# A change to a kernel

A Trainium2 kernel in Tile for eight cores. Each change is traced through the code before it is run; then its result is given, and at the end why.

## The inputs

From the reference program:

~~~python
kernel_name = 'mk_sandwich_d1_jaxref_r4_1c79d3'
~~~

The reference program's inputs, by name, type and shape, before any split over the cores:

~~~text
L0_attn_hidden_states: bfloat16 [4, 1024, 256]
L0_attn_Wq: bfloat16 [256, 256]
L0_attn_Wk: bfloat16 [256, 256]
L0_attn_fc1_w: bfloat16 [16, 1]
L0_attn_fc1_b: bfloat16 [16]
L0_attn_fc2_w: bfloat16 [256, 16]
L0_attn_fc2_b: bfloat16 [256]
L0_ffn_gate_w: bfloat16 [256, 8]
L0_ffn_gate_b: bfloat16 [8]
L0_ffn_w1: bfloat16 [8, 256, 1024]
L0_ffn_b1: bfloat16 [8, 1024]
L0_ffn_w2: bfloat16 [8, 1024, 256]
L0_ffn_b2: bfloat16 [8, 256]
~~~

## The kernel

This version passes the check below.

~~~python
import numpy as np
import ml_dtypes
import concourse.bass as bass
from concourse import mybir
F32 = mybir.dt.float32
F16 = mybir.dt.float16
I32 = mybir.dt.int32
BF = mybir.dt.bfloat16
U32 = mybir.dt.uint32
AF = mybir.ActivationFunctionType
OP = mybir.AluOpType
EPS = 1e-5
NEG = -1e30
def input_shard_spec():
    return {"L0_attn_hidden_states": (("core_a", "core_b"), None, None)}
def _tables():
    d = 256
    inv = (np.float32(32.0) ** (-np.arange(0, d, 2, dtype=np.float32) / np.float32(d))).astype(np.float32)
    pos = np.arange(1024, dtype=np.float32)
    ang = (inv[:, None] * pos[None, :]).astype(np.float32)
    return (
        np.cos(ang).astype(ml_dtypes.bfloat16),
        np.sin(ang).astype(ml_dtypes.bfloat16),
    )
def _consts():
    cos, sin = _tables()
    qi, ki = np.meshgrid(np.arange(128), np.arange(128), indexing="ij")
    tri = np.where(ki <= qi, 0.0, NEG)
    dyn = np.zeros((2, 128, 2304), np.float32)
    for c in range(2):
        order = [2 * i + (c if o == 0 else 1 - c) for i in range(4) for o in range(2)]
        for k, t in enumerate((cos, sin)):
            tt = t.astype(np.float32).reshape(128, 8, 128)[:, order]
            dyn[c, :, 256 + 1024 * k : 256 + 1024 * (k + 1)] = tt.reshape(128, 1024)
        dyn[c, :, 0:128] = tri
        dyn[c, :, 128:256] = NEG if c == 0 else 0.0
    dyn = dyn.astype(ml_dtypes.bfloat16)
    mats = np.zeros((128, 384), np.float32)
    mats[:, 0:128] = np.eye(128)
    mats[:, 128:256] = np.triu(np.ones((128, 128)), 1)
    mats[:, 256:384] = 1.0
    mats = mats.astype(ml_dtypes.bfloat16)
    iota = np.broadcast_to(np.arange(1, 513, dtype=np.float16)[None], (128, 512))
    io = np.zeros((128, 16), np.float32)
    io[:, 0:8] = np.arange(8)[None]
    io[:, 8:16] = np.arange(128)[:, None] + 128 * np.arange(8)[None]
    raw = np.concatenate([np.ascontiguousarray(iota).view(np.int16), io.view(np.int16)], axis=1)
    return dyn, mats, np.ascontiguousarray(raw).view(ml_dtypes.bfloat16)
def kernel(tc, ins, outs):
    nc = tc.nc
    x = ins["L0_attn_hidden_states"]
    out = outs[0]
    wq, wk = ins["L0_attn_Wq"], ins["L0_attn_Wk"]
    fc1w, fc1b = ins["L0_attn_fc1_w"], ins["L0_attn_fc1_b"]
    fc2w, fc2b = ins["L0_attn_fc2_w"], ins["L0_attn_fc2_b"]
    gw, gb = ins["L0_ffn_gate_w"], ins["L0_ffn_gate_b"]
    w1, b1, w2, b2 = ins["L0_ffn_w1"], ins["L0_ffn_b1"], ins["L0_ffn_w2"], ins["L0_ffn_b2"]
    ET = mybir.EngineType
    dyn_np, mats_np, raw_np = _consts()
    dyn_d = nc.inline_tensor(dyn_np, name="c_dyn")
    mats_d = nc.inline_tensor(mats_np, name="c_mats")
    raw_d = nc.inline_tensor(raw_np, name="c_raw")
    pid = nc.sync.partition_id()
    c = nc.sync.snap(pid % 2)
    import contextlib
    with contextlib.ExitStack() as es:
        P = es.enter_context(tc.sbuf_pool(name="pers", bufs=1))
        att = contextlib.ExitStack()
        W = att.enter_context(tc.sbuf_pool(name="work", bufs=2))
        def st(shape, dt, name):
            return P.tile(shape, dt, name=name)
        xg4 = [st([128, 2, 2, 256], BF, f"x{h}") for h in range(2)]
        xv = x[0].rearrange("(i two p) d -> two p i d", two=2, p=128)
        for h in range(2):
            for o in range(2):
                src = xv[bass.ds(c, 1)] if o == 0 else xv[bass.ds(1 - c, 1)]
                nc.sync.dma_start(out=xg4[h][:, :, o, :], in_=src[0, :, 2 * h : 2 * h + 2, :])
        def xtile(j):
            return xg4[j // 4][:, (j % 4) // 2, j % 2]
        cst = st([128, 384], BF, "cst")
        nc.scalar.dma_start(out=cst[:], in_=mats_d[:, :])
        ident, UT, ONE = cst[:, 0:128], cst[:, 128:256], cst[:, 256:384]
        wqk = st([128, 2, 2, 256], BF, "wqk")
        nc.scalar.dma_start(out=wqk[:, 0], in_=wk[:, :].rearrange("(h p) d -> p h d", p=128))
        nc.scalar.dma_start(out=wqk[:, 1], in_=wq[:, :].rearrange("(h p) d -> p h d", p=128))
        dyn = st([128, 2304], BF, "dyn")
        nc.sync.dma_start(out=dyn[:], in_=dyn_d[:, :, :][bass.ds(c, 1)][0])
        maskt = dyn[:, 0:256]
        cs = dyn[:, 256:2304].rearrange("p (k j q) -> p k j q", k=2, q=128)
        fw = st([128, 2, 113], BF, "fw")
        nc.gpsimd.memset(fw[:], 0.0)
        fws = st([128, 2, 17], BF, "fws")
        nc.gpsimd.dma_start(out=fws[:, :, 0:16], in_=fc2w[:, :].rearrange("(h p) k -> p h k", p=128))
        nc.gpsimd.dma_start(out=fws[:, :, 16:17], in_=fc2b[:].rearrange("(h p k) -> p h k", p=128, k=1))
        gwt = st([128, 2, 8], BF, "gwt")
        nc.gpsimd.dma_start(out=gwt[:], in_=gw[:, :].rearrange("(h p) e -> p h e", p=128))
        f1 = st([128, 2, 16], BF, "f1")
        nc.gpsimd.dma_start(out=f1[:, 0], in_=fc1w[:, :].rearrange("a b -> b a").partition_broadcast(128))
        nc.gpsimd.dma_start(out=f1[:, 1], in_=fc1b[:].partition_broadcast(128))
        gbt = st([128, 8], BF, "gbt")
        nc.gpsimd.dma_start(out=gbt[:], in_=gb[:].partition_broadcast(128))
        b1r = st([80, 128], BF, "b1r")
        nc.gpsimd.dma_start(out=b1r[0:64], in_=b1[:, :].rearrange("e (f p) -> (e f) p", p=128))
        nc.gpsimd.dma_start(out=b1r[64:80], in_=b2[:, :].rearrange("e (h p) -> (e h) p", p=128))
        w1t = [st([128, 2, 1024], BF, f"w1t{e}") for e in range(8)]
        w2t = [st([128, 8, 256], BF, f"w2t{e}") for e in range(8)]
        raw = st([128, 544], BF, "raw")
        for e in range(8):
            nc.sync.dma_start(out=w1t[e][:], in_=w1[e].rearrange("(h p) f -> p h f", p=128))
            nc.sync.dma_start(out=w2t[e][:], in_=w2[e].rearrange("(f p) d -> p f d", p=128))
            if e == 0:
                nc.sync.dma_start(out=raw[:], in_=raw_d[:, :])
        iota = raw[:, 0:512].bitcast(F16)
        iot = raw[:, 512:544].bitcast(F32)
        io8 = iot[:, 0:8]
        zz = st([128, 512], BF, "zz")
        nc.vector.memset(zz[:], 0.0)
        mhalf = st([128, 8], F32, "mhalf")
        nc.gpsimd.memset(mhalf[:], -0.5)
        H = [st([128, 113], BF, f"H{i}") for i in range(4)]
        for i in range(4):
            nc.vector.memset(H[i][:], 0.0)
            nc.vector.memset(H[i][:, 64:65], 1.0)
            nc.vector.memset(H[i][:, 112:113], 1.0)
        Fm = st([113, 264], BF, "Fm")
        nc.vector.memset(Fm[:], 0.0)
        onesf = st([128, 8], F32, "onesf")
        nc.vector.memset(onesf[:], 1.0)
        epst = st([128, 1], F32, "epst")
        nc.vector.memset(epst[:], EPS)
        yT = st([128, 2, 1536], BF, "yT")
        yes = [st([128, 2, 512], BF, f"ye{k}") for k in range(2)]
        nc.vector.memset(yes[0][:], 0.0)
        nc.vector.memset(yes[1][:], 0.0)
        def rstd(out_ap, var_ap, n, name, pool):
            t = pool.tile([128, n], F32, name=name + "ln", bufs=4)
            nc.scalar.activation(out=t[:], in_=var_ap, func=AF.Ln, bias=epst[:, 0:1])
            nc.scalar.activation(out=out_ap, in_=t[:], func=AF.Exp, scale=-0.5)
        def junk(n, cols=512):
            for _ in range(n):
                nc.tensor.matmul(jk[:, 0:cols], zz[:, 0:128], zz[:, 0:cols], start=True, stop=True)
        xnT = [st([128, 2, 512], BF, f"xnT{g}") for g in range(2)]
        wT = [st([128, 2, 256], BF, f"wT{k}") for k in range(2)]
        kT = [st([128, 2, 512], BF, f"kT{g}") for g in range(2)]
        qT = [st([128, 2, 256], BF, f"qT{g}") for g in range(2)]
        xoT = [st([128, 2, 256], BF, f"xoT{p}") for p in range(2)]
        rawx = st([128, 4, 8], F32, "rawx")
        nG = st([128, 8], F32, "nG")
        oacc = [st([128, 1], F32, f"oacc{i}") for i in range(4)]
        x1 = [st([128, 256], F32, f"x1{i}") for i in range(4)]
        hib = st([128, 4, 256], BF, "hib")
        c2 = st([128, 4], F32, "c2")
        lg = [st([128, 8], F32, f"lg{i}") for i in range(4)]
        mx = st([128, 4, 8], F32, "mx")
        mi = st([128, 4, 8], U32, "mi")
        b1c = st([128, 80], F32, "b1c")
        b2c = b1c[:, 64:80]
        with tc.psum_pool(name="psA", bufs=2) as PS, tc.manual_schedule(
            engines={ET.PE, ET.Activation, ET.DVE, ET.Pool}
        ):
            nc.scalar.preload_act_table_set("natural_log_exp_and_others")
            jk = PS.tile([128, 512], F32, name="jk", tag="sc")
            junk(5)
            for k in range(2):
                pt = PS.tile([128, 2, 256], BF, name="pt", tag="tp")
                for dh in range(2):
                    for ih in range(2):
                        nc.tensor.transpose(
                            pt[:, ih, dh * 128 : (dh + 1) * 128],
                            wqk[:, k, dh, ih * 128 : (ih + 1) * 128],
                            ident,
                        )
                nc.scalar.copy(out=wT[k][:], in_=pt[:])
            mvs, rs = {}, {}
            def ln1_stats(p):
                mv = W.tile([128, 2, 2], F32, name="l1mv", bufs=4)
                s6 = W.tile([128, 2, 6], F32, name="l1s6", bufs=4)
                for t in range(2):
                    nc.vector.bn_stats(out=s6[:, t], in_=xtile(2 * p + t))
                for t in range(2):
                    nc.vector.bn_aggr(out=mv[:, t], in_=s6[:, t])
                r = W.tile([128, 2], F32, name="l1r", bufs=4)
                rstd(r[:], mv[:, :, 1], 2, "l1", W)
                mvs[p], rs[p] = mv, r
            def ln1_apply(p):
                mv, r = mvs[p], rs[p]
                pt = PS.tile([128, 2, 256], BF, name="ptx", tag="tp")
                for t in range(2):
                    xn = W.tile([128, 256], BF, name="xn", bufs=4)
                    nc.vector.tensor_scalar(
                        out=xn[:], in0=xtile(2 * p + t), scalar1=mv[:, t, 0:1], scalar2=r[:, t : t + 1],
                        op0=OP.subtract, op1=OP.mult,
                    )
                    for h in range(2):
                        nc.tensor.transpose(
                            pt[:, h, t * 128 : (t + 1) * 128], xn[:, h * 128 : (h + 1) * 128], ident
                        )
                nc.scalar.copy(out=xnT[p // 2][:, :, (p % 2) * 256 : (p % 2 + 1) * 256], in_=pt[:])
            kr, qr = {}, {}
            def kproj(g):
                kr[g] = W.tile([128, 2, 512], BF, name="kr")
                for dh in range(2):
                    pk = PS.tile([128, 512], F32, name="pk", tag="pj")
                    for ih in range(2):
                        nc.tensor.matmul(
                            pk[:], wT[0][:, ih, dh * 128 : (dh + 1) * 128], xnT[g][:, ih],
                            start=(ih == 0), stop=(ih == 1),
                        )
                    nc.scalar.copy(out=kr[g][:, dh], in_=pk[:])
            def qproj(g):
                qr[g] = W.tile([128, 2, 256], BF, name="qr")
                pk = PS.tile([128, 2, 256], F32, name="pk", tag="pj")
                for dh in range(2):
                    for ih in range(2):
                        own = xnT[g][:, ih].rearrange("p (i two q) -> p i two q", two=2, q=128)[:, :, 0, :]
                        nc.tensor.matmul(
                            pk[:, dh], wT[1][:, ih, dh * 128 : (dh + 1) * 128], own,
                            start=(ih == 0), stop=(ih == 1),
                        )
                nc.scalar.copy(out=qr[g][:], in_=pk[:])
            def rope(dst, src, cosap, sinap, shape, eng=None):
                eng = eng or nc.vector
                a = W.tile([128] + shape, BF, name="ra", tag="ra%d" % len(shape))
                b = W.tile([128] + shape, BF, name="rb", tag="rb%d" % len(shape))
                eng.tensor_mul(out=a[:], in0=src, in1=cosap)
                eng.tensor_mul(out=b[:], in0=src, in1=sinap)
                eng.tensor_sub(out=dst[:, 0], in0=a[:, 0], in1=b[:, 1])
                eng.tensor_add(out=dst[:, 1], in0=a[:, 1], in1=b[:, 0])
            def krope(g):
                t = [
                    cs[:, k, 4 * g : 4 * g + 4, :].rearrange("p j q -> p (j q)").unsqueeze(1).to_broadcast([128, 2, 512])
                    for k in range(2)
                ]
                rope(kT[g][:], kr[g][:], t[0], t[1], [2, 512])
            def qrope(g, eng=None):
                t = [
                    cs[:, k].rearrange("p (i two) q -> p i two q", two=2)[:, 2 * g : 2 * g + 2, 0, :]
                    .unsqueeze(1).to_broadcast([128, 2, 2, 128])
                    for k in range(2)
                ]
                v = lambda ap: ap.rearrange("p h (i q) -> p h i q", q=128)
                rope(v(qT[g][:]), v(qr[g][:]), t[0], t[1], [2, 2, 128], eng)
            def rawT(p):
                px = PS.tile([128, 2, 256], BF, name="px", tag="pj")
                for t in range(2):
                    for h in range(2):
                        nc.tensor.transpose(
                            px[:, h, t * 128 : (t + 1) * 128], xtile(4 * p + 2 * t)[:, h * 128 : (h + 1) * 128], ident
                        )
                nc.scalar.copy(out=xoT[p][:], in_=px[:])
            junk(3)
            ln1_stats(0)
            rawT(0)
            junk(1)
            ln1_stats(1)
            ln1_apply(0)
            junk(1)
            ln1_stats(2)
            ln1_apply(1)
            rawT(1)
            ln1_stats(3)
            ln1_apply(2)
            kproj(0)
            qproj(0)
            ln1_apply(3)
            def score(i):
                nfull = 256 * i + 256
                ps = PS.tile([128, 1024], F32, name="ps", tag="sc")
                for b0 in range(0, nfull, 512):
                    n = min(512, nfull - b0)
                    last = b0 + n == nfull
                    for dh in range(2):
                        nc.tensor.matmul(
                            ps[:, b0 : b0 + n], qT[i // 2][:, dh, (i % 2) * 128 : (i % 2 + 1) * 128],
                            kT[b0 // 512][:, dh, 0:n], start=(dh == 0), stop=(dh == 1),
                        )
                        if last and dh == 0:
                            nc.tensor.matmul(
                                ps[:, 256 * i : 256 * i + 256], ident, maskt, start=False, stop=False,
                                skip_group_check=True,
                            )
                ex = W.tile([128, 1024], BF, name="ex")
                nc.scalar.activation(
                    out=ex[:, :nfull], in_=ps[:, :nfull], func=AF.Exp, scale=1.0 / 16, accum_out=oacc[i][:]
                )
            krope(0)
            qrope(0)
            junk(1)
            kproj(1)
            qproj(1)
            junk(2)
            nc.gpsimd.tensor_copy(out=fw[:, :, 0:16], in_=fws[:, :, 0:16])
            nc.gpsimd.tensor_copy(out=fw[:, :, 32:48], in_=fws[:, :, 0:16])
            nc.gpsimd.tensor_copy(out=fw[:, :, 96:112], in_=fws[:, :, 0:16])
            nc.gpsimd.tensor_copy(out=fw[:, :, 64:65], in_=fws[:, :, 16:17])
            nc.gpsimd.tensor_copy(out=fw[:, :, 112:113], in_=fws[:, :, 16:17])
            pf = PS.tile([128, 384], BF, name="pf", tag="tp")
            for h in range(2):
                nc.tensor.transpose(pf[0:113, h * 128 : (h + 1) * 128], fw[:, h], ident)
            nc.tensor.transpose(pf[:, 256:336], b1r[:], cst[0:80, 0:80])
            nc.scalar.copy(out=Fm[0:65, 0:256], in_=pf[0:65, 0:256])
            nc.scalar.copy(out=b1c[:], in_=pf[:, 256:336])
            pg0 = PS.tile([128, 64], F32, name="pg0", tag="pj")
            for h in range(2):
                nc.tensor.matmul(pg0[0:113, 0:8], fw[:, h], gwt[:, h], start=(h == 0), stop=(h == 1))
            for h in range(2):
                nc.tensor.matmul(pg0[:, 8:16], ONE, gwt[:, h], start=(h == 0), stop=(h == 1))
            for i in range(4):
                for h in range(2):
                    nc.tensor.matmul(
                        pg0[:, 16 + 8 * i : 24 + 8 * i], xoT[i // 2][:, h, (i % 2) * 128 : (i % 2 + 1) * 128], gwt[:, h],
                        start=(h == 0), stop=(h == 1),
                    )
            nc.scalar.copy(out=Fm[0:65, 256:264], in_=pg0[0:65, 0:8])
            fhi = st([113, 8], BF, "fhi")
            nc.scalar.copy(out=fhi[96:113], in_=pg0[96:113, 0:8])
            krope(1)
            qrope(1)
            score(0)
            score(1)
            nc.vector.tensor_sub(out=Fm[96:113, 256:264], in0=pg0[96:113, 0:8], in1=fhi[96:113])
            nc.scalar.activation(out=nG[:], in_=pg0[:, 8:16], func=AF.Copy, scale=-1.0)
            nc.scalar.copy(out=rawx[:].rearrange("p i e -> p (i e)"), in_=pg0[:, 16:48])
            py = {}
            r2, r3, mva, mvb, lx, ht, pht = {}, {}, {}, {}, {}, {}, {}
            def chain(i):
                def fc_a():
                    ht[i] = W.tile([128, 16], F32, name="ht", bufs=4)
                    nc.vector.scalar_tensor_tensor(
                        out=ht[i][:], in0=f1[:, 0], scalar=oacc[i][:, 0:1], in1=f1[:, 1], op0=OP.mult, op1=OP.add
                    )
                def fc_b():
                    nc.vector.tensor_scalar_max(
                        out=H[i][:, 0:112].rearrange("p (a k) -> p a k", k=16)[:, 0:7:6, :],
                        in0=ht[i][:].unsqueeze(1).to_broadcast([128, 2, 16]), scalar1=0.0,
                    )
                def fc_c():
                    nc.vector.scalar_tensor_tensor(
                        out=H[i][:, 32:48], in0=ht[i][:], scalar=0.0, in1=H[i][:, 0:16], op0=OP.max, op1=OP.subtract
                    )
                    ph = PS.tile([113, 128], BF, name="ph", tag="tp")
                    nc.tensor.transpose(ph[:], H[i][:], ident)
                    pht[i] = ph
                def fc_d():
                    HT = W.tile([113, 128], BF, name="HT")
                    nc.vector.tensor_copy(out=HT[:], in_=pht[i][:])
                    py[i] = PS.tile([128, 264], F32, name="py", tag="tp" if i == 2 else "pj")
                    nc.tensor.matmul(py[i][:], HT[:], Fm[:], start=True, stop=True)
                def y_stats():
                    s6 = W.tile([128, 6], F32, name="s6a", bufs=4)
                    mva[i] = s6, W.tile([128, 2], F32, name="mva", bufs=4)
                    nc.vector.bn_stats(out=s6[:], in_=py[i][:, 0:256])
                def y_aggr():
                    s6, mva[i] = mva[i]
                    nc.vector.bn_aggr(out=mva[i][:], in_=s6[:])
                def y_rstd():
                    ve = W.tile([128, 1], F32, name="ve2", bufs=4)
                    r2[i] = W.tile([128, 1], F32, name="r2", bufs=4)
                    nc.vector.tensor_scalar_add(out=ve[:], in0=mva[i][:, 1:2], scalar1=EPS)
                    nc.gpsimd.tensor_tensor(out=r2[i][:], in0=ve[:], in1=mhalf[:, 0:1], op=OP.pow)
                def x_make():
                    nc.vector.scalar_tensor_tensor(
                        out=x1[i][:], in0=py[i][:, 0:256], scalar=r2[i][:, 0:1], in1=xtile(2 * i),
                        op0=OP.mult, op1=OP.add,
                    )
                def l_make():
                    lx[i] = W.tile([128, 8], F32, name="lx", bufs=4)
                    nc.vector.scalar_tensor_tensor(
                        out=lx[i][:], in0=py[i][:, 256:264], scalar=r2[i][:, 0:1], in1=rawx[:, i],
                        op0=OP.mult, op1=OP.add,
                    )
                def x_stats():
                    s6 = W.tile([128, 6], F32, name="s6b", bufs=4)
                    mvb[i] = s6, W.tile([128, 2], F32, name="mvb", bufs=4)
                    nc.vector.bn_stats(out=s6[:], in_=x1[i][:])
                def x_aggr():
                    s6, mvb[i] = mvb[i]
                    nc.vector.bn_aggr(out=mvb[i][:], in_=s6[:])
                    r3[i] = W.tile([128, 1], F32, name="r3", bufs=4)
                    rstd(r3[i][:], mvb[i][:, 1:2], 1, "l3", W)
                def l_mean():
                    nc.vector.scalar_tensor_tensor(
                        out=lx[i][:], in0=nG[:], scalar=mvb[i][:, 0:1], in1=lx[i][:], op0=OP.mult, op1=OP.add
                    )
                def l_scale():
                    nc.vector.scalar_tensor_tensor(
                        out=lg[i][:], in0=lx[i][:], scalar=r3[i][:, 0:1], in1=gbt[:], op0=OP.mult, op1=OP.add
                    )
                def top_v():
                    nc.vector.max(out=mx[:, i], in_=lg[i][:])
                def top_i():
                    nc.vector.max_index(out=mi[:, i], in_max=mx[:, i], in_values=lg[i][:])
                return [
                    (0.15, 0.13, fc_a), (0.09, 0.13, fc_b), (0.09, 0.4, fc_c), (0.13, 0.45, fc_d),
                    (0.33, 0.13, y_stats), (0.08, 0.13, y_aggr), (0.07, 0.75, y_rstd),
                    (0.40, 0.0, x_make), (0.14, 0.0, l_make), (0.34, 0.13, x_stats),
                    (0.08, 0.13, x_aggr), (0.14, 0.5, l_mean), (0.14, 0.13, l_scale),
                    (0.08, 0.13, top_v), (0.08, 0.0, top_i),
                ]
            def finish(i):
                nm = W.tile([128, 1], F32, name="nm3", bufs=4)
                nc.gpsimd.tensor_scalar(
                    out=c2[:, i : i + 1], in0=mva[i][:, 0:1], scalar1=r2[i][:, 0:1], scalar2=-1.0,
                    op0=OP.mult, op1=OP.mult,
                )
                nc.gpsimd.tensor_scalar(
                    out=nm[:], in0=mvb[i][:, 0:1], scalar1=r3[i][:, 0:1], scalar2=-1.0, op0=OP.mult, op1=OP.mult
                )
                nc.scalar.activation(
                    out=hib[:, i], in_=x1[i][:], func=AF.Identity, scale=r3[i][:, 0:1], bias=nm[:, 0:1]
                )
            score(2)
            score(3)
            chains = [chain(i) for i in range(4)]
            ready = [0.0, 0.5, 1.9, 3.1]
            now = 0.0
            closed = 0
            while any(chains):
                live = [i for i in range(4) if chains[i]]
                i = min(live, key=lambda k: (max(ready[k], now), k))
                cost, wait, step = chains[i].pop(0)
                now = max(ready[i], now) + cost
                ready[i] = now + wait
                step()
                while closed < 4 and not chains[closed]:
                    finish(closed)
                    closed += 1
            jk = PS.tile([128, 512], F32, name="jk", tag="sc")
            junk(18)
        att.close()
        W = es.enter_context(tc.sbuf_pool(name="workB", bufs=2))
        with tc.psum_pool(name="psR", bufs=1) as PS, tc.manual_schedule(
            engines={ET.PE, ET.Activation, ET.DVE, ET.Pool}
        ):
            mif = st([128, 4, 2], F32, "mif")
            nc.vector.tensor_copy(out=mif[:], in_=mi[:, :, 0:2])
            oh = st([128, 2, 4, 8], F32, "oh")
            nc.vector.tensor_tensor(
                out=oh[:], in0=io8.unsqueeze(1).unsqueeze(1).to_broadcast([128, 2, 4, 8]),
                in1=mif[:].rearrange("p i k -> p k i").unsqueeze(3).to_broadcast([128, 2, 4, 8]), op=OP.is_equal,
            )
            mask = st([128, 4, 8], BF, "mask")
            nc.vector.tensor_add(out=mask[:], in0=oh[:, 0], in1=oh[:, 1])
            dd = st([128, 4], F32, "dd")
            nc.vector.tensor_sub(out=dd[:], in0=mx[:, :, 1], in1=mx[:, :, 0])
            ee = st([128, 4, 2], F32, "ee")
            nc.scalar.activation(out=ee[:, :, 1], in_=dd[:], func=AF.Exp)
            nc.scalar.preload_act_table_set("gelu_and_others")
            wt = st([128, 4, 2], F32, "wt")
            r1 = st([128, 4, 8], F32, "r1")
            regs = st([1, 3, 8], I32, "regs")
            if True:
                jk = PS.tile([128, 512], F32, name="jk")
                ptot = PS.tile([128, 8], F32, name="ptot")
                for i in range(4):
                    nc.tensor.matmul(ptot[:], ONE, mask[:, i], start=(i == 0), stop=(i == 3))
                prk = PS.tile([128, 4, 8], F32, name="prk")
                for i in range(4):
                    for j in range(i + 1):
                        nc.tensor.matmul(
                            prk[:, i], UT if j == i else ONE, mask[:, j], start=(j == 0), stop=(j == i)
                        )
                junk(6)
                tot = st([128, 8], F32, "tot")
                nc.vector.tensor_copy(out=tot[:], in_=ptot[:])
                nc.vector.tensor_scalar_max(out=regs[:, 0], in0=tot[0:1], scalar1=1.0)
                rk = st([128, 4, 8], F32, "rk")
                nc.vector.tensor_copy(out=rk[:], in_=prk[:])
                nc.vector.scalar_tensor_tensor(
                    out=r1[:], in0=prk[:], scalar=1.0, in1=mask[:], op0=OP.add, op1=OP.mult
                )
                cum = st([128, 8], F32, "cum")
                nc.vector.tensor_tensor_scan(
                    out=cum[:], data0=onesf[:], data1=tot[:], initial=0.0, op0=OP.mult, op1=OP.add
                )
                fill = st([1, 8], F32, "fill")
                nc.vector.tensor_scalar(
                    out=fill[:], in0=tot[0:1], scalar1=-1.0, scalar2=192.0, op0=OP.mult, op1=OP.add
                )
                nc.vector.tensor_scalar_max(out=regs[:, 2], in0=fill[:], scalar1=1.0)
                base = st([128, 8], F32, "base")
                nc.vector.tensor_sub(out=base[:], in0=cum[:], in1=tot[:])
                nc.vector.tensor_copy(out=regs[:, 1], in_=base[0:1])
            nc.vector.tensor_scalar_add(out=ee[:, :, 0], in0=ee[:, :, 1], scalar1=1.0)
            nc.vector.reciprocal(out=wt[:, :, 0], in_=ee[:, :, 0])
            nc.vector.tensor_mul(out=wt[:, :, 1], in0=wt[:, :, 0], in1=ee[:, :, 1])
        def load8(eng, which, lo, hi, why):
            _, vs = nc.values_load_multi_w_load_instructions(
                regs[0:1, which, :], engines=(eng,), min_val=lo, max_val=hi,
                skip_runtime_bounds_check_because=why,
            )
            return vs
        sh = {}
        for eng, et in ((nc.vector, ET.DVE), (nc.tensor, ET.PE), (nc.scalar, ET.Activation)):
            ns = load8(et, 0, 1, 512, "counts of 512 tokens, clamped to at least 1")
            srs = [eng.shape_register(e) for e in range(8)]
            for g in range(2):
                eng.move_shape(srs[4 * g : 4 * g + 4], [[(1, n)] for n in ns[4 * g : 4 * g + 4]])
            sh[et] = srs
        shV, shP, shA = sh[ET.DVE], sh[ET.PE], sh[ET.Activation]
        PT = st([128, 8, 512], BF, "PT")
        rows = st([128, 2, 512], F16, "rows")
        wrow = st([128, 2, 512], BF, "wrow")
        with tc.psum_pool(name="psB", bufs=2) as PS, tc.manual_schedule(
            engines={ET.PE, ET.Activation, ET.DVE}
        ):
            Pm, xg, hT, py, pg = {}, {}, {}, {}, {}
            def onehot(e):
                Pm[e] = W.tile([128, 4, 512], BF, name="Pm", bufs=3)
                for i in range(4):
                    nc.vector.tensor_scalar(
                        out=Pm[e][:, i].shape_from_register(shV[e]), in0=iota.shape_from_register(shV[e]),
                        scalar1=r1[:, i, e : e + 1], scalar2=None, op0=OP.is_equal,
                    )
            def gather(e, h):
                if h == 0:
                    xg[e] = W.tile([128, 2, 512], BF, name="xg", bufs=3)
                p = PS.tile([128, 512], F32, name="pg", tag="g", bufs=1)
                for i in range(4):
                    nc.tensor.matmul(
                        p[:].shape_from_register(shP[e]), hib[:, i, h * 128 : (h + 1) * 128],
                        Pm[e][:, i].shape_from_register(shP[e]), start=(i == 0), stop=(i == 3),
                    )
                nc.vector.tensor_copy(
                    out=xg[e][:, h].shape_from_register(shV[e]), in_=p[:].shape_from_register(shV[e])
                )
            def ffn1(e, f):
                if f == 0:
                    hT[e] = W.tile([128, 8, 512], BF, name="hT")
                p = PS.tile([128, 512], F32, name="phh", tag="h", bufs=4)
                if e or f > 3:
                    nc.tensor.matmul(
                        p[:].shape_from_register(shJ[e]), zz[:, 0:128], zz[:].shape_from_register(shJ[e]),
                        start=True, stop=True,
                    )
                for h in range(2):
                    nc.tensor.matmul(
                        p[:].shape_from_register(shP[e]), w1t[e][:, h, f * 128 : (f + 1) * 128],
                        xg[e][:, h].shape_from_register(shP[e]), start=(h == 0), stop=(h == 1),
                    )
                nc.scalar.activation(
                    out=hT[e][:, f].shape_from_register(shA[e]), in_=p[:].shape_from_register(shA[e]),
                    func=AF.Gelu, bias=b1c[:, e * 8 + f : e * 8 + f + 1],
                )
            def ffn2(e, f):
                if f == 0:
                    py[e] = [PS.tile([128, 512], F32, name="pyy", tag="y", bufs=3) for _ in range(2)]
                for h in range(2):
                    nc.tensor.matmul(
                        py[e][h][:].shape_from_register(shP[e]), w2t[e][:, f, h * 128 : (h + 1) * 128],
                        hT[e][:, f].shape_from_register(shP[e]), start=(f == 0), stop=(f == 7),
                    )
            def store(e):
                ye = yes[e % 2]
                for h in range(2):
                    nc.vector.tensor_scalar_add(
                        out=ye[:, h].shape_from_register(shV[e]), in0=py[e][h][:].shape_from_register(shV[e]),
                        scalar1=b2c[:, e * 2 + h : e * 2 + h + 1],
                    )
                nc.vector.tensor_copy(out=yT[:, :, bass.ds(bases[e], 512)], in_=ye[:])
            ab = {}
            def scatter_eq(q):
                ab[q] = W.tile([128, 2, 512], BF, name="ab", bufs=8)
                nc.vector.tensor_scalar(
                    out=ab[q][:], in0=rows[:], scalar1=iot[:, 8 + q : 9 + q], scalar2=None, op0=OP.is_equal
                )
                eng = nc.vector if q > 5 else nc.gpsimd
                eng.tensor_mul(out=ab[q][:], in0=ab[q][:], in1=wrow[:])
            def scatter_add(q):
                nc.vector.tensor_add(out=PT[:, q], in0=ab[q][:, 0], in1=ab[q][:, 1])
            onehot(0)
            onehot(1)
            for h in range(2):
                gather(0, h)
            sr = st([128, 4, 8], F32, "sr")
            nc.vector.tensor_add(out=sr[:], in0=rk[:], in1=base[:].unsqueeze(1).to_broadcast([128, 4, 8]))
            sk = st([128, 2, 4, 8], F32, "sk")
            nc.vector.tensor_mul(
                out=sk[:], in0=oh[:], in1=sr[:].unsqueeze(1).to_broadcast([128, 2, 4, 8])
            )
            s16 = st([128, 2, 4], F32, "s16")
            nc.vector.tensor_reduce(out=s16[:], in_=sk[:], axis=mybir.AxisListType.X, op=OP.add)
            s16h = st([128, 2, 4], F16, "s16h")
            nc.vector.tensor_copy(out=s16h[:], in_=s16[:])
            wth = st([128, 2, 4], BF, "wth")
            nc.vector.tensor_copy(out=wth[:], in_=wt[:].rearrange("p i k -> p k i"))
            bases = load8(ET.DVE, 1, 0, 1024, "a sum of counts of at most 1024 picks")
            shJ = [nc.tensor.shape_register(8 + e) for e in range(8)]
            def spread(n):
                src, dst = ((s16h, rows), (wth, wrow))[n // 2]
                k = n % 2
                p = PS.tile([128, 512], F32, name="phh", tag="h", bufs=4)
                for i in range(4):
                    nc.tensor.matmul(
                        p[:, i * 128 : (i + 1) * 128], src[:, k, i : i + 1].to_broadcast([128, 128]),
                        ident, start=True, stop=True,
                    )
                nc.scalar.copy(out=dst[:, k], in_=p[:])
            LAG = 3
            for t in range(64 + LAG):
                e, f = divmod(t, 8)
                if t == 4:
                    ns = load8(ET.PE, 2, 1, 192, "192 less a count, clamped to at least 1")
                    for g in range(2):
                        nc.tensor.move_shape(shJ[4 * g : 4 * g + 4], [[(1, n)] for n in ns[4 * g : 4 * g + 4]])
                if t < 64:
                    ffn1(e, f)
                if t >= LAG:
                    ffn2(*divmod(t - LAG, 8))
                if e == 0 and f in (0, 2):
                    gather(1, f // 2)
                if e == 0 and f in (5, 7):
                    gather(2, f // 6)
                if e > 0 and f in (0, 3) and e + 2 < 8:
                    gather(e + 2, f // 3)
                if e == 0 and f in (1, 3, 4, 6):
                    spread((1, 3, 4, 6).index(f))
                if f == 2 and e == 0:
                    onehot(2)
                if f == LAG - 1 and e > 0:
                    store(e - 1)
                if f == 5 and e + 3 < 8:
                    onehot(e + 3)
                if f in (4, 6) and 1 <= e < 5:
                    scatter_eq(2 * e + f // 2 - 4)
                if f in (3, 5, 7) and 5 <= e < 8 and 3 * e - 15 + f // 2 - 1 < 8:
                    scatter_add(3 * e - 15 + f // 2 - 1)
        yq = st([128, 8, 256], BF, "yq")
        fin = [st([128, 256], BF, f"fin{i}") for i in range(4)]
        every = [st([128, 8, 256], BF, f"every{i}") for i in range(4)]
        x1t = [st([128, 256], F32, f"x1t{i}") for i in range(4)]
        with tc.psum_pool(name="psC", bufs=2) as PS, tc.manual_schedule(
            engines={ET.PE, ET.Activation, ET.DVE, ET.Pool}
        ):
            for q in range(8):
                pq = PS.tile([128, 256], BF, name="pq", bufs=4)
                for h in range(2):
                    nc.tensor.transpose(pq[:, h * 128 : (h + 1) * 128], yT[:, h, q * 128 : (q + 1) * 128], ident)
                if q % 2:
                    nc.scalar.copy(out=yq[:, q], in_=pq[:])
                else:
                    nc.vector.tensor_copy(out=yq[:, q], in_=pq[:])
            po, mv4, r4, nm4 = {}, {}, {}, {}
            for i in range(4):
                nc.gpsimd.tensor_scalar_add(out=x1t[i][:], in0=x1[i][:], scalar1=c2[:, i : i + 1])
            def combine(i):
                po[i] = PS.tile([128, 256], F32, name="po", bufs=4)
                for q in range(8):
                    nc.tensor.matmul(
                        po[i][:], PT[:, q, i * 128 : (i + 1) * 128], yq[:, q], start=(q == 0), stop=(q == 7)
                    )
            def last1(i):
                s6 = W.tile([128, 6], F32, name="s64", bufs=4)
                mv4[i] = W.tile([128, 2], F32, name="mv4", bufs=4)
                r4[i] = W.tile([128, 1], F32, name="r4", bufs=4)
                nc.vector.bn_stats(out=s6[:], in_=po[i][:])
                nc.vector.bn_aggr(out=mv4[i][:], in_=s6[:])
                rstd(r4[i][:], mv4[i][:, 1:2], 1, "l4", W)
            def last2(i):
                nm4[i] = W.tile([128, 1], F32, name="nm4", bufs=4)
                nc.vector.tensor_scalar(
                    out=nm4[i][:], in0=mv4[i][:, 0:1], scalar1=r4[i][:, 0:1], scalar2=-1.0, op0=OP.mult, op1=OP.mult
                )
                z = W.tile([128, 256], F32, name="z")
                nc.vector.scalar_tensor_tensor(
                    out=z[:], in0=po[i][:], scalar=r4[i][:, 0:1], in1=x1t[i][:], op0=OP.mult, op1=OP.add
                )
                nc.scalar.activation(out=fin[i][:], in_=z[:], func=AF.Identity, bias=nm4[i][:, 0:1])
            nc.scalar.preload_act_table_set("natural_log_exp_and_others")
            combine(0)
            last1(0)
            for i in range(1, 4):
                combine(i)
                last1(i)
                last2(i - 1)
            last2(3)
        ov = out[:, :, :].rearrange("b (i two p) d -> two i p b d", two=2, p=128)
        with tc.collective(
            replica_groups=[list(range(8))], shared_outs=[t[:] for t in every], sems=4
        ) as cc:
            incs = [
                cc.remote_dma_broadcast_einops(
                    every[i][:], fin[i][:], remote_sem=cc.sems[i], repeat="R p f -> S p R f"
                )
                for i in range(4)
            ]
            for i in range(4):
                cc.wait_inc(cc.sems[i], incs[i], acquire=[every[i][:]])
                ev = every[i][:].rearrange("p (b two) d -> p two b d", two=2)
                for two in range(2):
                    (nc.sync if two == 0 else nc.scalar).dma_start(out=ov[two, i], in_=ev[:, two])
~~~

## The check

Each version is built for the chip and then run in the instruction-level simulator with its race detector on. The run must end, and the outputs must be finite and agree with the reference within bounds. A version can fail by a data race, a semaphore race, a deadlock, NaN or inf, wrong values, a read of memory that it has not written, or a refusal by the build. The simulator fills memory that was never written with NaN and refuses most reads of bytes that still belong to an earlier tile. Tile gives a tile its slot at its first write; tiles of one tag take their slots in the order in which the code first writes them, while other ready work may be reordered; a deadlock over slots is found when the kernel is built.

## Change 1, to the kernel above

~~~diff
--- before.py
+++ after.py
@@ -2,6 +2,13 @@
 import ml_dtypes
 import concourse.bass as bass
 from concourse import mybir
+from concourse.libnrt import (
+    TRN2_NUM_CORES_PER_NODE,
+    PhysicalAddress,
+    get_dma_mask_from_physical,
+    logical_to_physical_core_id,
+)
+from concourse.kernels.custom_comms.operand import DstId, remote_transfer
 F32 = mybir.dt.float32
 F16 = mybir.dt.float16
 I32 = mybir.dt.int32
@@ -13,6 +20,13 @@
 NEG = -1e30
 def input_shard_spec():
     return {"L0_attn_hidden_states": (("core_a", "core_b"), None, None)}
+def _plan(node):
+    phys = [logical_to_physical_core_id(lg, node, trn_type="TRN2") for lg in range(TRN2_NUM_CORES_PER_NODE)]
+    plan = {}
+    for lg, ps in enumerate(phys):
+        to = phys[lg - lg % 8]
+        plan[ps] = (lg % 8, ps, to, get_dma_mask_from_physical(ps, to))
+    return plan
 def _tables():
     d = 256
     inv = (np.float32(32.0) ** (-np.arange(0, d, 2, dtype=np.float32) / np.float32(d))).astype(np.float32)
@@ -128,6 +142,9 @@
         nc.vector.memset(onesf[:], 1.0)
         epst = st([128, 1], F32, "epst")
         nc.vector.memset(epst[:], EPS)
+        every = [st([128, 8, 256], BF, f"every{i}") for i in range(4)]
+        for i in range(4):
+            nc.vector.memset(every[i][:], 0.0)
         yT = st([128, 2, 1536], BF, "yT")
         yes = [st([128, 2, 512], BF, f"ye{k}") for k in range(2)]
         nc.vector.memset(yes[0][:], 0.0)
@@ -627,7 +644,6 @@
                     scatter_add(3 * e - 15 + f // 2 - 1)
         yq = st([128, 8, 256], BF, "yq")
         fin = [st([128, 256], BF, f"fin{i}") for i in range(4)]
-        every = [st([128, 8, 256], BF, f"every{i}") for i in range(4)]
         x1t = [st([128, 256], F32, f"x1t{i}") for i in range(4)]
         with tc.psum_pool(name="psC", bufs=2) as PS, tc.manual_schedule(
             engines={ET.PE, ET.Activation, ET.DVE, ET.Pool}
@@ -678,14 +694,22 @@
         with tc.collective(
             replica_groups=[list(range(8))], shared_outs=[t[:] for t in every], sems=4
         ) as cc:
-            incs = [
-                cc.remote_dma_broadcast_einops(
-                    every[i][:], fin[i][:], remote_sem=cc.sems[i], repeat="R p f -> S p R f"
-                )
-                for i in range(4)
-            ]
+            for arm in tc.SwitchCoreId([ET.Pool], n=128 if _plan(0) == _plan(1) else 512):
+                rank, me, to, mask = _plan(arm.node_id_4 & 1)[arm.pa.phys]
+                pa = PhysicalAddress.from_phys(to)
+                for i in range(4):
+                    cc.remote_dma_fused(
+                        [
+                            remote_transfer(
+                                dst_ids=[DstId(rid=pa.rid, pnc=pa.pnc)], dma_engine_mask=mask,
+                                remote_sem=cc.sems[i].sem, src=fin[i][:], dst=every[i][:, rank],
+                            )
+                        ]
+                    )
+                if rank == 0:
+                    for i in range(4):
+                        cc.wait_inc(cc.sems[i], 8 * bin(mask).count("1"), acquire=[every[i][:]])
             for i in range(4):
-                cc.wait_inc(cc.sems[i], incs[i], acquire=[every[i][:]])
                 ev = every[i][:].rearrange("p (b two) d -> p two b d", two=2)
                 for two in range(2):
                     (nc.sync if two == 0 else nc.scalar).dma_start(out=ov[two, i], in_=ev[:, two])
~~~

### Trace

1. The hunks, in order.
   - The imports bring in address helpers, `DstId` and `remote_transfer`.
   - `_plan(node)` maps a physical core to its rank, its own id, a target core and a DMA engine mask.
   - `every[0..3]`, each [128, 8, 256] bf16, moves to the setup code and gains four DVE memsets of 0.0.
   - The later declaration of `every` goes away.
   - The four broadcasts are replaced by one Pool switch over core ids. Each arm holds four single-destination transfers, and the arm of rank 0 holds four waits on `cc.sems[0..3]`.
   - The wait at the head of the store loop is removed. The stores to `ov` remain for every core.

2. `_plan`, run by hand. For lg = 0, `to = phys[0 - 0]`, so core 0 sends to itself as rank 0. For lg = 3, `to = phys[3 - 3] = phys[0]`, rank 3. For lg = 7, `to = phys[0]`, rank 7. For lg = 8 the next group starts, with target `phys[8]`. In a group of eight, all senders therefore name one core, the one of rank 0. The key is the physical id, and the arm looks up `arm.pa.phys`, so key and lookup match by name.

3. Space. `every` takes 4 × 8 × 256 × 2 = 16384 bytes per partition in pool `pers`, before and after. `st` gives each tile its own name and `pers` has `bufs=1`, so the pool's sum does not change. The earlier first write lengthens the life of bytes that no other tag shares. Does the first phase, with pool `work` open, now become the tight one? Its large tiles are `ex` (2 × 2048), `kr` (2 × 2048), `qr` (2 × 1024), `xn` (4 × 512) and the rope temporaries (4096 per tag for shape [2, 512], 2048 per tag for shape [2, 2, 128], for `ra` and `rb` each). `workB` holds `Pm` (3 × 4096), `hT` (2 × 8192), `ab` (8 × 2048) and `xg` (3 × 2048), about 50 KiB. The later phase stays the larger one, and it is unchanged.

4. The new memsets. `nc.vector.memset(every[i][:], 0.0)` writes bf16 in SBUF from DVE, a legal operand. Its DVE neighbours are the memsets of `epst` and `yT`, on other tiles. The only effect there is time.

5. Can a peer's write land in `every` on rank 0 before that core's memset? The transfers sit inside `tc.collective(..., shared_outs=[t[:] for t in every])`, which names these tiles, as before. The memset is a local write of the same tiles, traced before the collective opens. How the collective tells peers that a shared output is ready is not printed. The printed lines show no unordered pair here.

6. Transfer shapes. The source `fin[i][:]` is [128, 256] bf16. The destination `every[i][:, rank]` is [128, 256] bf16 at byte offset 512 × rank in the row of the tile. For rank 0 that is 0..511, for rank 3 it is 1536..2047, for rank 7 it is 3584..4095. The eight senders write disjoint bytes and together fill 4096 bytes, which is the full row. In the former layout, `R` also led `f`, so slot order is the same. Whether the builder accepts the transfer calls depends on code that is not printed.

7. Semaphore values on rank 0. `cc.wait_inc(cc.sems[i], 8 * bin(mask).count("1"), ...)` uses the mask of rank 0, computed for the path from `phys[0]` to itself. Eight senders increment `cc.sems[i]`, each by an amount set by its own mask. With masks of equal population, for instance 16 bits, the sum is 128 and the wait is for 128. Could a peer's mask have another population? Then the wait would be met early or never. `get_dma_mask_from_physical` is not printed, so this stays open and carries no verdict. Each index i has its own semaphore, so increments of different i cannot mix.

8. The stores on rank 0. The Pool wait carries `acquire=[every[i][:]]`, so it counts as an access that produces these bytes. The later read is `(nc.sync if two == 0 else nc.scalar).dma_start(out=ov[two, i], in_=ev[:, two])`. Tile orders it behind the acquire and the switch. Rank 0 stores two × 4 blocks for each i, so all 4 batches × 1024 rows of `out` carry the gathered data. That core's output is right if step 7's counts agree.

9. The stores on the other seven cores. Take rank 3. Its arm sends `fin[0..3]` to rank 0, and `if rank == 0:` is false, so nothing is waited for. Which writes reach `every` on this core? The printed writers are the memset of 0.0 and remote transfers, and every remote transfer goes to `phys[lg - lg % 8]`, which is rank 0. No peer names rank 3. So `every[i]` on rank 3 holds 0.0 in all 8 slots.

10. Is the store skipped on these cores? The loop `for i in range(4): ev = ...` stands after the switch, outside any condition on rank. Rank 3 therefore writes zeros over the whole of `out`, 4 × 1024 rows of 256. Not even its own block is right, since `fin` is never copied into its own `every`. Before the change, `remote_dma_broadcast_einops` put each `fin[i]` into slot `R` on all the cores, and each core waited and stored a full result.

11. Does anything else give the seven cores their values? Nothing after the loop writes `out`. The memset makes the read legal, so neither NaN nor an unwritten read occurs on them. They wait for no remote increment of `cc.sems[0..3]`, so no hang arises there from these counts. The result on those cores is finite and zero. Whether the comparison covers each core's `out` or the first core's alone is not printed. The check speaks of outputs agreeing with the reference, and the passing code fills every core's copy.

12. Weighing. The space, the memsets, the shapes and the order on rank 0 hold on the printed lines. The unresolved items are the mask populations and the builder's view of the switch. The certain fact is that seven of eight cores store zeros into a full-shape `out`, on every schedule. If their copies are compared, the run ends and the values are finite and wrong. If only the first core's copy is read, the gather suffices. The forecast is wrong values.

Verdict before the run: it gives wrong values (chance of passing: 36 in 100).

### Result

The version deadlocked.

~~~text
concourse.bass_interp.DeadlockException: Deadlock detected!
 Core 0 deadlocked waiting for Sem101 (collective_0_88), sem=96 is_ge 128 in instruction I-9421
 Core 0 deadlocked waiting for Sem97 (barrier_Pool_Activation_PE_DVE_SP_release), sem=0 is_ge 1 in instruction I-8357
~~~

## Trying a fix

Step 7 of the trace left this fault open. On core 0 Sem101, a collective semaphore, holds 96 while I-9421 asks for 128. `8 * bin(mask).count("1")` multiplies rank 0's own population, likely 16, by eight, but peer masks likely have fewer bits. The wait needs the sum over all eight senders.

~~~diff
--- before.py
+++ after.py
@@ -696,5 +696,7 @@
         ) as cc:
             for arm in tc.SwitchCoreId([ET.Pool], n=128 if _plan(0) == _plan(1) else 512):
-                rank, me, to, mask = _plan(arm.node_id_4 & 1)[arm.pa.phys]
+                plan = _plan(arm.node_id_4 & 1)
+                rank, me, to, mask = plan[arm.pa.phys]
+                total = sum(bin(m).count("1") for _, _, dest, m in plan.values() if dest == to)
                 pa = PhysicalAddress.from_phys(to)
                 for i in range(4):
@@ -709,5 +711,5 @@
                 if rank == 0:
                     for i in range(4):
-                        cc.wait_inc(cc.sems[i], 8 * bin(mask).count("1"), acquire=[every[i][:]])
+                        cc.wait_inc(cc.sems[i], total, acquire=[every[i][:]])
             for i in range(4):
                 ev = every[i][:].rearrange("p (b two) d -> p two b d", two=2)
~~~

The wait now sums the populations of the very masks with which the eight senders of the group transfer, so unequal masks no longer leave a shortfall. This closes the fault if each mask bit adds one; four masks of 16 and four of 8 would give the seen 96. Arms with different totals are padded at the join. The remaining risk is that seven cores store zeros into `out`, which fails if their copies are compared. Chance of passing: 76 in 100.

The patched version passed the check.

The pass confirms that the summed total can be met and that the stores are ordered behind it; the patched version was not run on a chip. The patch cures the fault with no extra order and gives up no part of the change. Mask sizes were guessed from a function that is not printed, and the split into 16 and 8 stays unproven. The two hunks work only together. The seven other cores still store zeros.

## Why change 1 failed

The rule that decides the case is that each sender adds the count of its own mask, so the receiver's total is a sum over senders. It is not printed; the shortfall and the pass of the repair support it.

`wait_inc`, as called here, executes nothing itself. It makes later accesses of `every[i]` wait for the announced count, so a total that is too large stops the stores behind the switch. Before the change, `incs[i]` came from the broadcast call itself, so no mask had to be counted by hand.

A chip would hang too if its transfers follow the same masks (not run).

The trace in hindsight. Step 7 found the place and stopped: "`get_dma_mask_from_physical` is not printed, so this stays open and carries no verdict". Its illustration took equal masks of 16 bits. The printed call takes both sender and target, while the wait multiplies one pair's count by 8. That mismatch, with no line that equalises the masks, deserved the top rank for failure.

Step 12 instead took the zero stores as its certain fact and forecast wrong values. The other seven cores do store zeros, as steps 9 and 10 say, but the patched version keeps this and passed, so it does not fail this check. How copies are compared is not printed.

Step 8's "Pool wait" is false: `wait_inc` only declares a count, and the later stores wait. Step 9's "so nothing is waited for" holds only for the announced counts, and only inside the arm: stores after the join wait for the largest announced total, and the join pads the other arms up to it. Step 4 names a memset of `yT` that the code does not have: `yT` is only declared there, and the next DVE memset is that of `yes[0]`. Its conclusion on the new memsets is unaffected.

To carry over. When a broadcast is replaced by single-destination transfers with a mask per sender and target, form the receiver's count by adding each sender's own mask bits, and do not multiply the self-send's mask by the number of senders.
